# A change to a kernel

A Trainium2 kernel in raw Bass. Each change is traced through the code before it is run; then its result is given, and at the end why.

## The inputs

From the reference program:

~~~python
kernel_name = 'mk_conv_seq_d4_conv_nchw64_r4_9de1a8'
~~~

The reference program's inputs, by name, type and shape:

~~~text
x: float32 [8, 16, 64, 64]
L0_conv_ln_w: float32 [16]
L0_conv_ln_b: float32 [16]
L0_conv_w01: float32 [16, 1, 1, 7]
L0_conv_b01: float32 [16]
L0_conv_w11: float32 [16, 1, 1, 11]
L0_conv_b11: float32 [16]
L0_conv_w21: float32 [16, 1, 1, 21]
L0_conv_b21: float32 [16]
L0_conv_w02: float32 [16, 1, 7, 1]
L0_conv_b02: float32 [16]
L0_conv_w12: float32 [16, 1, 11, 1]
L0_conv_b12: float32 [16]
L0_conv_w22: float32 [16, 1, 21, 1]
L0_conv_b22: float32 [16]
L0_conv_proj_w: float32 [16, 16]
L0_conv_proj_b: float32 [16]
L1_conv_gauss_kernel: float32 [9, 9]
L1_conv_w1: float32 [16, 32]
L1_conv_b1: float32 [32]
L1_conv_w2: float32 [32, 1]
L1_conv_b2: float32 [1]
L2_conv_shift1: float32 [1, 16, 1, 1]
L2_conv_shift2: float32 [1, 16, 1, 1]
L2_conv_weight: float32 [16, 16, 3, 3]
L2_conv_w1: float32 [1, 16, 1, 1]
L2_conv_gamma: float32 [16]
L2_conv_beta: float32 [16]
L2_conv_running_mean: float32 [16]
L2_conv_running_var: float32 [16]
L3_conv_gauss_kernel: float32 [9, 9]
L3_conv_w1: float32 [16, 32]
L3_conv_b1: float32 [32]
L3_conv_w2: float32 [32, 1]
L3_conv_b2: float32 [1]
~~~

## The kernel

This version passes the check below. Parts that the changes do not touch are left out, as marked.

~~~python
from contextlib import ExitStack
import numpy as np
import concourse.bass as bass
from concourse import mybir
F32 = mybir.dt.float32
F32R = mybir.dt.float32r
ALU = mybir.AluOpType
ACT = mybir.ActivationFunctionType
P = 128
B, C, H, W = 8, 16, 64, 64
HEADS = 8
CP = C // HEADS
PIX = H * W
BANK = 512
# ... lines 15 to 20 left out
KG = 9
R = KG // 2
BLK = 8
PADDED = H + 2 * R
CB = W // BLK
RB = H // BLK
QC = 2 * BLK
HIDDEN = 32
HALF = B // 2
# ... lines 30 to 34 left out
VECS = ["ln_w", "ln_b", "proj_b", "shift1", "shift2", "gamma", "beta", "mean", "var", "w1",
        "g1_b1", "g1_b2", "g3_b1", "g3_b2"]
VEC = {name: i for i, name in enumerate(VECS)}
def spread(ap, shape):
    return ap.broadcast_to(list(shape))
def build(nc, d, band, out):
    keep = ExitStack()
    with keep:
        def sb(stack, name, shape):
            return stack.enter_context(nc.sbuf_tensor(name, shape, F32))
        def sem(name):
            return keep.enter_context(nc.semaphore(name))
        ident = sb(keep, "ident", [P, P])
        vec = sb(keep, "vec", [P, len(VECS)])
        pad_a = sb(keep, "pad_a", [P, PADDED, PADDED])
        ps = keep.enter_context(nc.psum_tensor("ps", [P, 8, BANK], F32))
        later = {}
        for name, shape in (("gmask", [P, 2, BLK * BLK]), ("outblk", [P, 2, 64]),
                            ("g1_gband", [P, 2, BLK * BLK]), ("g1_w1", [P, 2, P]), ("g1_w2", [P, 2, 32]),
                            ("g3_gband", [P, 2, BLK * BLK]), ("g3_w1", [P, 2, P]), ("g3_w2", [P, 2, 32]),
                            ("c_weight", [P, TAPS * P])):
# ... lines 56 to 86 left out
        wb = keep.enter_context(nc.sbuf_tensor("wb", [P, TAPS, P], F32R))
# ... lines 88 to 96 left out
        with ExitStack() as g:
            blur(nc, sem, lambda n, s: sb(g, "g3_" + n, s), "g3", later, ident, vec, ps, pad_b, norm, None, out)
def turned_view(lay):
    return lay[:].rearrange("p n b h -> p (n b h)").rearrange("p (m i) -> p m i", i=32)
def l0_norm(nc, sem, sb, d, ident, vec, pad_a, ps, x0, xrow, xcol, toep, onehot, beta,
# ... lines 102 to 144 left out
    with nc.Block() as block:
        @block.sync
        def _(sp):
            xv = d["x"].rearrange("b (n cp) h w -> cp b n (h w)", cp=CP)
            sp.dma_start(centre[:], d["centre"]).then_inc(centre_in, 16)
            for j in range(4):
                cols = slice(j * PIX // 4, (j + 1) * PIX // 4)
                for cp in range(CP):
                    sp.dma_start(x0[64 * cp:64 * cp + 64, cols],
                                 xv[cp].rearrange("b n f -> (b n) f")[:, cols]).then_inc(x_in[j], 16)
            sp.wait_ge(taps_summed, 2)
            sp.dma_start(band, taps[:, 0, :]).then_inc(band_out, 16)
            sp.wait_ge(band_out, 16)
            for t in range(2):
                for k in range(2):
                    src = bass.AP(tensor=band.tensor, offset=t * C * BAND, ap=[[1, W], [BAND, C], [1, W]])
                    part = slice(64 * k, 64 * k + 64) if t == 0 else slice(k, P, 2)
                    sp.dma_start(windows[part, t], src).then_inc(windows_in, 16)
            for name, (t, arrived) in later.items():
                sp.dma_start(t[:], d[name]).then_inc(arrived, 16)
            sp.wait_ge(centred, CHUNKS)
            sp.dma_start(x0[:], d["x"].rearrange("b c h w -> (b c) (h w)")).then_inc(x_again, 16)
# ... lines 167 to 180 left out
        def _(pe):
# ... lines 182 to 190 left out
            for a in range(2):
                pe.wait_ge(xc_copied, 6 + a)
                for q in range(4):
                    pe.wait_ge(squared, 4 * a + q + 1)
                    mm = pe.matmul(ps[32 * q:32 * q + 32, 5 + a, :], meansel[:],
                                   sq[:, BANK * (4 * a + q):BANK * (4 * a + q + 1)], start=True, stop=True)
                mm.then_inc(var_mm, 1)
            for a in range(2):
                pe.wait_ge(xc_copied, 1 + a)
                pe.wait_ge(var_out[a], 1)
                for c in range(4):
                    tr = pe.transpose(ps[:, a, P * c:P * c + P], var_row[:, BANK * a + P * c:BANK * a + P * c + P],
                                      ident[:])
                tr.then_inc(var_turned, 1)
            pe.wait_ge(bias_read, 1)
            for t in range(PXT):
# ... lines 207 to 209 left out
                tr = pe.transpose(ps[:, t // 4, P * (t % 4):P * (t % 4) + P],
                                  wide[:, t].rearrange("p c b n -> p (c b n)"), ident[:])
                if t % 4 == 3:
                    tr.then_inc(rstd_spread, 1)
            for base, lines in ((0, sq[:].rearrange("p (i m) -> p i m", m=P)),
                                (CHUNKS, sq[:].rearrange("p (m i) -> p i m", m=P))):
                for g in range(CHUNKS):
# ... lines 217 to 220 left out
                    for i in range(4):
                        tr = pe.transpose(ps[:, g, P * i:P * i + P], lines[:, 4 * g + i], ident[:])
                    tr.then_inc(turned, 1)
# ... lines 224 to 232 left out
        def _(act):
# ... lines 234 to 238 left out
            for j in range(CHUNKS):
                act.wait_ge(xc_copied, j + 1)
                act.activation(sq[:, j * BANK:(j + 1) * BANK], xc[:, j * BANK:(j + 1) * BANK],
                               ACT.Square).then_inc(squared, 1)
            act.wait_ge(var_mm, 2)
            act.copy(var_row[:, BANK:2 * BANK], ps[:, 6, :]).then_inc(var_out[1], 1)
# ... lines 245 to 249 left out
            for j in range(CHUNKS):
                act.wait_ge(scaled, j + 1)
                act.activation(sq[:, j * BANK:(j + 1) * BANK], xc[:, j * BANK:(j + 1) * BANK],
                               ACT.Identity, bias=vec[:, VEC["ln_b"]:VEC["ln_b"] + 1],
                               scale=vec[:, VEC["ln_w"]:VEC["ln_w"] + 1]).then_inc(normed, 1)
            for lay, base in ((xrow, 0), (xcol, CHUNKS)):
                for g in range(1, CHUNKS, 2):
                    act.wait_ge(turned, base + g + 1)
                    act.copy(turned_out(lay, g), turned_in(g)).then_inc(evac_s, 1)
        @block.vector
        def _(dve):
            dve.wait_ge(taps_in, 16)
            for k in (1, 2):
                if k == 2:
                    dve.wait_ge(taps_summed, 1)
                dve.tensor_tensor(taps[:, 0], taps[:, 0], taps[:, k], ALU.add).then_inc(taps_summed, 1)
            for j in range(CHUNKS):
                dve.wait_ge(centred, j + 1)
                dve.tensor_copy(xc[:, j * BANK:(j + 1) * BANK], ps[:, j, :]).then_inc(xc_copied, 1)
# ... lines 269 to 271 left out
            dve.tensor_copy(var_row[:, 0:BANK], ps[:, 5, :]).then_inc(var_out[0], 1)
            for a in range(2):
                dve.wait_ge(var_turned, a + 1)
                tiles = ps[:, a, :].rearrange("p (c q m) -> p q c m", c=4, q=4)[:, :, :, 0:B]
                dve.tensor_scalar(var[:].rearrange("p (a q c b) -> p a q c b", a=2, q=4, c=4)[:, a], tiles,
                                  LN_EPS, None, ALU.add).then_inc(eps_added, 1)
            dve.wait_ge(rooted, 1)
            dve.reciprocal(rstd[:].rearrange("p t b -> p (t b)"), std[:]).then_inc(rstd_ready, 1)
# ... lines 280 to 282 left out
            for j in range(CHUNKS):
                dve.wait_ge(rstd_spread, j + 1)
                dve.tensor_tensor(xc[:, j * BANK:(j + 1) * BANK], xc[:, j * BANK:(j + 1) * BANK],
                                  ps[:, j, :], ALU.mult).then_inc(scaled, 1)
# ... lines 287 to 290 left out
def l0_conv(nc, sem, sb, ident, onehot, ps, xrow, xcol, toep, projblk, beta, o1c, o2r, rn):
# ... lines 292 to 318 left out
    TENSORS = ((xrow, 1, 0, 0), (o1c, 2, 0, 1), (xcol, 3, 1, 0), (o2r, 0, 1, 1))
    SUM_BANK, NORM_BANK = 6, 7
# ... lines 321 to 331 left out
    with nc.Block() as block:
        @block.tensor
        def _(pe):
            for j in range(JOBS):
# ... lines 336 to 338 left out
                for cp in range(CP):
                    mm = pe.matmul(ps[:, j % 4, 256 * cp:256 * cp + 256], toep[:, t, CP * n + cp, :],
                                   channels(t, n)[:, cp], start=True, stop=True)
                mm.then_inc(conv_mm, 1)
            for j in range(JOBS):
# ... lines 344 to 350 left out
                for i in range(4):
                    mm = pe.transpose(ps[:, j % 4, P * i:P * i + P], turned_view(lay[t])[:, :, 4 * g + i], ident[:])
                mm.then_inc(turn_mm, 1)
            def norm_sums(i, half):
# ... lines 355 to 357 left out
                for m in heads:
                    q = 32 * (m % 4)
                    mm = pe.matmul(ps[q:q + 32, SUM_BANK, :], onehot[:, 2 * TENSORS[i][1] + half, :], sqs[:, m, :],
                                   start=(i == 0 and half == 0), stop=(i == 3 and half == 1))
                mm.then_inc(summed, 1)
            for i, (_, _, t, inner) in enumerate(TENSORS):
                for g in range(CHUNKS):
# ... lines 365 to 372 left out
                    for cp in range(CP):
                        for side in range(2):
                            q = 64 * cp + 32 * side
                            mm = pe.matmul(ps[q:q + 32, j % 4, :],
# ... lines 377 to 379 left out
                    mm.then_inc(proj_mm, 1)
# ... lines 381 to 385 left out
            for k in range(4):
                tr = pe.transpose(ps[:, NORM_BANK, P * k:P * k + P], sums[:, P * k:P * k + P], ident[:])
            tr.then_inc(nsq_mm, 1)
        @block.gpsimd
        def _(pool):
            for i in range(len(TENSORS)):
                pool.wait_ge(proj_out, CHUNKS * (i + 1))
                for m in ON_POOL:
# ... lines 394 to 396 left out
                    pool.tensor_tensor(sqs[:, m, :], src, src, ALU.mult).then_inc(squared_p, 1)
# ... lines 398 to 413 left out
        def _(act):
            def act_square(i, m):
                act.wait_ge(proj_out, CHUNKS * (i + 1))
                if i > 0:
                    act.wait_ge(summed, 2 * (i - 1) + m // 4 + 1)
                act.activation(sqs[:, m, :], TENSORS[i][0][:, m].rearrange("p b h -> p (b h)"),
                               ACT.Square).then_inc(squared_s, 1)
            evacuate(act, act.copy, 1, conv_s, turn_s)
            for i, (_, _, t, _) in enumerate(TENSORS):
                for g in range(CHUNKS):
# ... lines 424 to 427 left out
                    act.activation(biased[:, j % 4, :], ps[:, j % 4, :], ACT.Identity, bias=beta[:, t:t + 1],
                                   scale=1.0).then_inc(proj_biased, 1)
# ... lines 430 to 437 left out
        def _(dve):
# ... lines 439 to 456 left out
            dve.reciprocal(rn[:], root[:]).then_inc(rn_ready, 1)
def l0_attention(nc, sem, sb, ident, ps, o1r, o1c, o2c, o2r, rn, attn_c, attn_r, after):
# ... lines 459 to 465 left out
    V = H + 1
# ... lines 467 to 480 left out
    NORM, SCORE, OUT = (0, 1), (2, 3), ((4, 5), (6, 7))
# ... lines 482 to 484 left out
    def is0(m):
        return isinstance(m, int) and m == 0
    def head(lay, m):
        return lay[:, bass.ds(m, 1)].rearrange("p o b h -> p (o b h)")
    def flat(t):
        return t[:].rearrange("p b h -> p (b h)")
    def spread_norms(pe, m, s, pair):
        if pair == 0:
            pe.wait_ge(rn_head, m + 1)
        for t in (2 * pair, 2 * pair + 1):
            if not (is0(m) and pair == 0):
                pe.wait_ge(unit, 4 * m + t - 1)
            for k in range(4):
                tr = pe.transpose(ps[:, NORM[t % 2], P * k:P * k + P],
                                  spread(rnh[s][:, 4 * t + k:4 * t + k + 1], [P, P]), ident[:])
            tr.then_inc(rn_spread, 1)
    def scores(pe, m, s):
        for t, (q, k) in enumerate(((q1[s], k1), (q2[s], k2))):
            pe.wait_ge(unit, 4 * m + 2 * t + 2)
            for b in range(B):
                for lo, hi in QUAD:
                    mm = pe.matmul(ps[lo:hi, SCORE[t], 64 * b:64 * b + 64], k[:, b, :], q[:, b, :],
                                   start=True, stop=True)
            mm.then_inc(score_mm, 1)
    def outputs(pe, m, s, t):
# ... lines 510 to 513 left out
        for first in range(2):
            for b0 in range(B // 2):
                for i, (b, bank) in enumerate(((b0, OUT[t][0]), (b0 + 4, OUT[t][1]))):
                    lo, hi = QUAD[first ^ i]
                    mm = pe.matmul(ps[lo:hi, bank, V * b0:V * b0 + V], e[t][lo:hi, b, :],
                                   v[s][t][lo:hi, b, :], start=True, stop=True)
        mm.then_inc(av_mm, 1)
# ... lines 521 to 526 left out
    def values(act, m, s):
        for t, src in enumerate((o1c, o2r)):
            if not (isinstance(m, int) and m < 2):
                act.wait_ge(av_mm, 2 * (m - 2) + t + 1)
            act.copy(v[s][t][:, :, 0:H], head(src, m).rearrange("p (b h) -> p b h", b=B)).then_inc(v_head, 1)
    def act_head(act, m, s, more):
        for t in range(2):
            act.wait_ge(score_mm, 2 * m + t + 1)
            act.activation(flat(e[t]), ps[:, SCORE[t], :], ACT.Exp).then_inc(exped, 1)
        if more:
            values(act, m + 1, 1 - s)
    def normalise(dve, m, s, pair):
        dst = ((q1[s], k1), (q2[s], k2))[pair]
        src = ((o2r, o1r), (o1c, o2c))[pair]
        if not (isinstance(m, int) and m < 2):
            dve.wait_ge(attn_out, 2 * (m - 2) + 2)
        for i in range(2):
            t = 2 * pair + i
            dve.wait_ge(rn_spread, 4 * m + t + 1)
            dve.tensor_tensor(flat(dst[i]), head(src[i], m), ps[:, NORM[i], :], ALU.mult).then_inc(unit, 1)
    def finish(dve, m, s, t):
        sums = ps[:, OUT[t][0]:OUT[t][1] + 1, 0:HALF * V].rearrange("p k (b c) -> p k b c", c=V)
        dve.wait_ge(av_mm, 2 * m + t + 1)
        if not is0(m):
            dve.wait_ge(averaged, 2 * m + t - 1)
        dve.reciprocal(rz[t][:].rearrange("p (k b) -> p k b", k=2), sums[:, :, :, H]).then_inc(rz_ready, 1)
        dve.wait_ge(rz_ready, 2 * m + t + 1)
        if not is0(m):
            dve.wait_ge(attn_out, 2 * m + t - 1)
        dve.tensor_tensor(mean[t][:].rearrange("p (k b) h -> p k b h", k=2), sums[:, :, :, 0:H],
                          spread(rz[t][:].rearrange("p (k b) -> p k b", k=2).unsqueeze(3), [P, 2, HALF, H]),
                          ALU.mult).then_inc(averaged, 1)
        dve.wait_ge(averaged, 2 * m + t + 1)
        dst = (attn_c, attn_r)[t][:, :, bass.ds(m, 1), :].rearrange("p b o h -> p b (o h)")
        dve.tensor_tensor(dst, mean[t][:], (q2, q1)[t][s][:], ALU.add).then_inc(attn_out, 1)
# ... lines 562 to 566 left out
    def norms(pool, m, s):
        if not (isinstance(m, int) and m < 2):
            pool.wait_ge(rn_spread, 4 * (m - 1))
        pool.tensor_copy(rnh[s][:], rn[:, bass.ds(16 * m, 16)]).then_inc(rn_head, 1)
# ... lines 571 to 573 left out
    def heads_of(eng, head_steps):
        for m in range(2):
            head_steps(eng, m, m, True)
        with eng.Fori(0, 2) as i:
# ... lines 578 to 585 left out
    with nc.Block() as block:
        @block.tensor
        def _(pe):
            for pair in range(2):
                spread_norms(pe, 0, 0, pair)
# ... lines 591 to 599 left out
        def _(dve):
            for pair in range(2):
                normalise(dve, 0, 0, pair)
# ... lines 603 to 611 left out
def l0_out(sem, sb, vec, ps, x0, x_again, attn_c, attn_r, out_weights, pad, turned):
# ... lines 613 to 621 left out
    rows = attn_r[:].rearrange("p (q b) n h -> p q h (b n)", q=2)
    HALF_H, HALF_W, STRIP = H // 2, W // 2, 16
# ... lines 624 to 626 left out
    def on_tensor(pe, wait_attention):
        def project(g):
            top, left, low, right = corner(g)
            first = top - HALF_H * low
            for q in range(2):
                pe.matmul(ps[64 * q:64 * q + 64, g, :], outblk[:, low, :],
                          turned_c[:, q, left:left + HALF_W, first:first + STRIP].rearrange("p w h -> p h w"),
                          start=True, stop=False)
            for q in range(2):
                mm = pe.matmul(ps[64 * q:64 * q + 64, g, :], outblk[:, right, :],
                               turned_r[:, q, top:top + STRIP, :], start=False, stop=True)
            mm.then_inc(projected, 1)
# ... lines 639 to 646 left out
    def on_vector(dve, wait_attention):
        pb = vec[:, VEC["proj_b"]:VEC["proj_b"] + 1]
        dve.tensor_tensor(bias2[:], pb, pb, ALU.add).then_inc(bias2_ready, 1)
# ... lines 650 to 652 left out
            for q in range(2):
                part = slice(STRIP * j, STRIP * j + STRIP)
                dve.transpose(turned_c[:, q, part], columns[:, q, part]).then_inc(cols_turned, 1)
        def add(g):
            top, left, low, right = corner(g)
            dve.wait_ge(projected, g + 1)
            dve.scalar_tensor_tensor(
                out=pad[:, R + top:R + top + STRIP, R + left:R + left + HALF_W],
                in0=ps[:, g, :].rearrange("p (h w) -> p h w", w=HALF_W), scalar=bias2[:, 0:1],
                in1=x0[:].rearrange("p (h w) -> p h w", w=W)[:, top:top + STRIP, left:left + HALF_W],
                op0=ALU.add, op1=ALU.add).then_inc(added, 1)
        dve.wait_ge(x_again, 16)
        for j in range(4):
            for q in range(2):
                part = slice(STRIP * j, STRIP * j + STRIP)
                dve.transpose(turned_r[:, q, part], rows[:, q, part]).then_inc(rows_turned, 1)
            if j > 0:
                add(2 * j - 2)
                add(2 * j - 1)
        add(CHUNKS - 2)
        add(CHUNKS - 1)
    return on_tensor, on_scalar, on_vector
def blur(nc, sem_, sb, tag, later, ident, vec, ps, pad, norm, to_clear, out, beside=None):
    def sem(name):
        return sem_(f"{tag}_{name}")
    names = (tag + "_w1", tag + "_w2", tag + "_gband", "gmask")
    w1, w2, gband_in, gmask = (later[name][0] for name in names)
    arrived = [later[name][1] for name in names]
# ... lines 681 to 691 stand in the diff
    stats = sb("stats", [P, RB, 6])
    mv = sb("mv", [P, 2])
# ... lines 694 to 699 stand in the diff
    xt_mm = sem("xt_mm")
    xt_out = sem("xt_out")
# ... lines 702 to 711 stand in the diff
    num_turned = sem("num_turned")
    rz_ready = sem("rz_ready")
    mixed = sem("mixed")
    low_mm = sem("low_mm")
    enhanced = sem("enhanced")
    stat = sem("stat")
    tail = sem("tail")
    rooted = sem("rooted")
    finished = [sem(f"finished{k}") for k in range(2)]
    stored = sem("stored")
# ... lines 722 to 774 stand in the diff
            for t in range(2):
# ... lines 776 to 782 stand in the diff
    def pe_turn(pe, r, i):
        pe.wait_ge(num_out, 2 * r + i + 1)
        if i == 1:
            pe.wait_ge(mixed, 2 * r + 1)
        elif not is0(r):
            pe.wait_ge(enhanced, r)
        for k in range(4):
            tr = pe.transpose(ps[:, NT_BANK, P * k:P * k + P], num[i][:, P * k:P * k + P], ident[:])
        tr.then_inc(num_turned, 1)
    def pe_low(pe, r):
        pe.wait_ge(mixed, 2 * r + 2)
        for k in range(4):
            px = mix[:, k].rearrange("p b c -> p (b c)")
# ... lines 796 to 901 stand in the diff
        dve.reciprocal(rz[:], nt[:, :, :, C]).then_inc(rz_ready, 1)
        dve.wait_ge(rz_ready, 2 * r + i + 1)
        if i == 0 and not is0(r):
            dve.wait_ge(low_mm, r)
        dve.tensor_tensor(mix[:, :, HALF * i:HALF * i + HALF, :], nt[:, :, :, 0:C],
                          spread(rz[:].unsqueeze(3), [P, 4, HALF, C]), ALU.mult).then_inc(mixed, 1)
    def dve_enhance(dve, r):
        dve.wait_ge(low_mm, r + 1)
        rows = pad[:, bass.ds(BLK * r + R, BLK), R:R + W].rearrange("p r (k c) -> p r k c", c=BLK)
        low = ps[:, NT_BANK, :].rearrange("p (k r c) -> p r k c", k=CB, r=BLK)
        dve.tensor_tensor(rows, rows, low, ALU.add).then_inc(enhanced, 1)
    def dve_stats(dve, r):
        dve.wait_ge(enhanced, r + 1)
# ... lines 915 to 938 stand in the diff
            row(eng, r, r, Row(r))
# ... lines 940 to 946 stand in the diff
                result[:, j * PIX // 4:(j + 1) * PIX // 4].rearrange("p (h w) -> p h w", w=W))
# ... lines 948 to 953 stand in the diff
                    cols = slice(j * PIX // 4, (j + 1) * PIX // 4)
                    sp.dma_start(out[:, cols], result[:, cols]).then_inc(stored, 16)
# ... lines 956 to 1002 stand in the diff
            if out is not None:
                act.wait_ge(tail, 5)
                for j in range(1, 4, 2):
                    rows, dst = quarter(j)
                    act.activation(dst, rows, ACT.Identity, bias=shift[:, 0:1], scale=norm[:, 1:2])\
# ... lines 1008 to 1013 stand in the diff
                                     in0=gband_in[:].rearrange("p t m -> p (t m)"), scalar=-4.5,
                                     in1=gmask[:].rearrange("p t m -> p (t m)"),
# ... lines 1016 to 1024 stand in the diff
            dve.wait_ge(tail, 1)
            dve.tensor_scalar(std[:, 0:1], mv[:, 1:2], NORM_EPS, None, ALU.add).then_inc(tail, 1)
            dve.wait_ge(rooted, 1)
            dve.reciprocal(norm[:, 1:2], std[:, 1:2]).then_inc(tail, 1)
            dve.tensor_copy(norm[:, 0:1], mv[:, 0:1]).then_inc(tail, 1)
            if out is not None:
                dve.wait_ge(tail, 4)
                dve.scalar_tensor_tensor(out=shift[:], in0=norm[:, 0:1], scalar=-1.0, in1=norm[:, 1:2],
                                         op0=ALU.mult, op1=ALU.mult).then_inc(tail, 1)
                for j in range(0, 4, 2):
                    rows, dst = quarter(j)
                    dve.tensor_scalar(dst, rows, norm[:, 0:1], norm[:, 1:2], ALU.subtract, ALU.mult)\
                        .then_inc(finished[0], 1)
def binary_weights(dve, raw, negative, wb, loaded, ready):
    dve.wait_ge(loaded, 16)
    dve.tensor_scalar(negative[:], raw[:], 0.0, None, ALU.is_lt).then_inc(ready, 1)
    dve.wait_ge(ready, 1)
    dve.scalar_tensor_tensor(out=wb[:].rearrange("p t m -> p (t m)"), in0=raw[:], scalar=0.0,
                             in1=negative[:], op0=ALU.is_gt, op1=ALU.subtract).then_inc(ready, 1)
def binconv(nc, sem_, sb, sbr, vec, ps, wb, norm, pad, pad_to):
    def sem(name):
        return sem_("c_" + name)
    HALO = H + 2
    high = sbr("high", [P, HALO, HALO])
    rest = sbr("rest", [P, HALO, HALO])
    tap1 = sb("tap1", [P, TAPS])
    tapk = sb("tapk", [P, 3, 3])
    colk = sb("colk", [P, 3, 3])
    edge = sb("edge", [P, 3, 3])
    shift_map = sb("shift_map", [P, ROWS + 2, W])
    bn = sb("bn", [P, 4])
    resid = [sb(f"resid{s}", [P, ROWS, W]) for s in range(2)]
    lin = [sb(f"lin{s}", [P, ROWS, W]) for s in range(2)]
# ... lines 1058 to 1068 left out
    col = lambda name: vec[:, VEC[name]:VEC[name] + 1]
    TAP_BANK = 7
    def piece_rows(g):
        return (0 if g == 0 else ROWS * g + 2), ROWS * g + ROWS + 2
    def piece(t, g, off=0):
        first, last = piece_rows(g)
        return t[:, off + first:off + last, off:off + HALO]
    def fresh(g):
        first, last = max(0, piece_rows(g)[0] - 1), min(H, piece_rows(g)[1] - 1)
        return pad[:, R + first:R + last, R:R + W]
    def chunk(t, g):
        return t[:, R + ROWS * g:R + ROWS * g + ROWS, R:R + W]
    with nc.Block() as block:
        @block.tensor
        def _(pe):
            for g in range(CHUNKS):
# ... lines 1085 to 1088 left out
                for t in range(TAPS):
                    dh, dw = t // 3, t % 3
                    for part in (high, rest):
                        mm = pe.matmul(ps[:, g % 4, :], wb[:, t, :],
                                       part[:, ROWS * g + dh:ROWS * g + dh + ROWS, dw:dw + W],
                                       start=(k == 0), stop=(k == 2 * TAPS - 1))
                        k += 1
                mm.then_inc(conv_mm, 1)
                if g == 0:
                    for t in range(TAPS):
                        mm = pe.matmul(ps[:, TAP_BANK, 2 * t:2 * t + 2], wb[:, t, :].bitcast(F32),
                                       vec[:, VEC["shift1"]:VEC["shift1"] + 2], start=True, stop=True)
                    mm.then_inc(tap_mm, 1)
        @block.scalar
        def _(act):
            for g in range(CHUNKS):
                act.wait_ge(normed, g + 1)
                act.copy(piece(high, g), piece(pad, g, R - 1)).then_inc(rounded, 1)
# ... lines 1107 to 1110 left out
        def _(dve):
            def normalise(g):
                dve.tensor_scalar(fresh(g), fresh(g), norm[:, 0:1], norm[:, 1:2], ALU.subtract, ALU.mult)\
                    .then_inc(normed, 1)
            def rest_of(g):
                dve.wait_ge(rounded, g + 1)
                dve.tensor_tensor(piece(rest, g), piece(pad, g, R - 1), piece(high, g).bitcast(F32),
                                  ALU.subtract).then_inc(split, 1)
            dve.tensor_scalar(bn[:, 2:3], col("var"), NORM_EPS, None, ALU.add).then_inc(bn_step, 1)
# ... lines 1120 to 1125 left out
            dve.reciprocal(bn[:, 1:2], bn[:, 3:4]).then_inc(bn_step, 1)
            dve.wait_ge(bn_step, 2)
            dve.tensor_tensor(bn[:, 0:1], bn[:, 1:2], col("gamma"), ALU.mult).then_inc(bn_step, 1)
            dve.wait_ge(bn_step, 3)
            dve.tensor_tensor(bn[:, 2:3], bn[:, 0:1], col("mean"), ALU.mult).then_inc(bn_step, 1)
            dve.scalar_tensor_tensor(out=bn[:, 1:2], in0=col("w1"), scalar=1.0, in1=bn[:, 0:1],
                                     op0=ALU.add, op1=ALU.mult).then_inc(bn_step, 1)
# ... lines 1133 to 1138 left out
            dve.scalar_tensor_tensor(out=tapk[:].rearrange("p r c -> p (r c)"), in0=taps[:, 1],
                                     scalar=col("w1"), in1=tap1[:], op0=ALU.mult, op1=ALU.add)\
                .then_inc(map_step, 1)
            step = 2
            for src, dst in ((lambda i: tapk[:, :, i], lambda i: colk[:, :, i]),
                             (lambda i: colk[:, i, :], lambda i: edge[:, i, :])):
                dve.wait_ge(map_step, step)
                dve.tensor_tensor(dst(0), src(1), src(2), ALU.add).then_inc(map_step, 1)
                dve.tensor_tensor(dst(2), src(0), src(1), ALU.add).then_inc(map_step, 1)
                dve.wait_ge(map_step, step + 2)
                dve.tensor_tensor(dst(1), dst(2), src(2), ALU.add).then_inc(map_step, 1)
# ... lines 1150 to 1153 left out
            dve.tensor_scalar(ef, ef, bn[:, 0:1], bn[:, 2:3], ALU.mult, ALU.add).then_inc(map_step, 1)
            dve.wait_ge(map_step, step + 1)
            first = step + 1
            for rows, cls in ((slice(0, 1), 0), (slice(1, ROWS + 1), 1), (slice(ROWS + 1, ROWS + 2), 2)):
                n = rows.stop - rows.start
                for cols, ccls in ((slice(0, 1), 0), (slice(1, W - 1), 1), (slice(W - 1, W), 2)):
                    dve.tensor_copy(shift_map[:, rows, cols],
                                    spread(edge[:, cls:cls + 1, ccls:ccls + 1], [P, n, cols.stop - cols.start]))\
                        .then_inc(map_step, 1)
            for g in range(CHUNKS):
# ... lines 1164 to 1167 left out
                if g == 0:
                    dve.wait_ge(map_step, first + 9)
# ... lines 1170 to 1172 left out
                dve.tensor_tensor(resid[g % 2][:], chunk(pad, g), shift_map[:, at:at + ROWS], ALU.add)\
# ... lines 1174 to 1178 left out
                dve.scalar_tensor_tensor(out=lin[g % 2][:].rearrange("p r w -> p (r w)"), in0=ps[:, g % 4, :],
                                         scalar=bn[:, 1:2], in1=resid[g % 2][:].rearrange("p r w -> p (r w)"),
                                         op0=ALU.mult, op1=ALU.add).then_inc(lin_ready, 1)
# ... lines 1182 to 1184 left out
def shape_constants():
    ident = np.eye(P, dtype=np.float32)
# ... lines 1187 to 1201 left out
def lay_out(i):
# ... lines 1203 to 1209 left out
    vec = np.zeros((P, len(VECS)), np.float32)
# ... lines 1211 to 1216 left out
    for tag, lay in (("g1", "L1_conv_"), ("g3", "L3_conv_")):
        vec[:, VEC[tag + "_b1"]] = f[lay + "b1"][part % HIDDEN]
        vec[:, VEC[tag + "_b2"]] = f[lay + "b2"][0]
        w1 = np.zeros((P, 2, HALF, HIDDEN), np.float32)
# ... lines 1221 to 1231 left out
    for t in range(2):
        for k, width in enumerate(KW):
            first = W - 1 - width // 2
            taps[t, k, :, first:first + width] = f[f"L0_conv_w{2 - k}{t + 1}"].reshape(C, width)
    a["taps"] = taps.transpose(0, 2, 1, 3).reshape(2 * C, len(KW), BAND)
    one = np.ones(1, np.float32)
# ... lines 1238 to 1269 left out
~~~

## The check

Each version is built for the chip and then run in the instruction-level simulator with its race detector on. The run must end, and the outputs must be finite and agree with the reference within bounds. A version can fail by a data race, a semaphore race, a deadlock, NaN or inf, wrong values, a read of memory that it has not written, or a refusal by the build. The simulator fills memory that was never written with NaN and refuses most reads of bytes that still belong to an earlier tile.

## Change 1, to the kernel above

~~~diff
--- before.py
+++ after.py
@@ -681,11 +681,13 @@
     gband = sb("exponents", [P, 2, BLK * BLK])
     tile = [sb(f"tile{s}", [P, CB, BLK, QC]) for s in range(2)]
     xt = [sb(f"xt{s}", [P, CB, B, 2 * C]) for s in range(2)]
-    hid = [sb(f"hid{i}", [P, CB, BLK, BLK]) for i in range(2)]
-    sm = [sb(f"sm{i}", [P, 4 * B]) for i in range(2)]
+    hid = sb("hid", [P, 2, CB, BLK, BLK])
     relu = sb("relu", [P, P])
+    ks_sq = sb("ks_sq", [P, P])
+    one = sb("one", [P, 1])
+    srow = [sb(f"srow{s}", [P, P]) for s in range(2)]
     scl = [sb(f"scl{s}", [P, 4, B]) for s in range(2)]
-    wgt = [[sb(f"wgt{s}{u}", [P, 2, CB, BLK * BLK]) for u in range(B)] for s in range(2)]
+    wgt = [[sb(f"wgt{s}{k}", [P, 2, 2, CB, BLK * BLK]) for k in range(HALF)] for s in range(2)]
     num = [sb(f"num{s}", [P, BANK]) for s in range(2)]
     rz = sb("rzb", [P, 4, HALF])
     mix = sb("mix", [P, 4, B, C])
@@ -694,6 +696,9 @@
     std = sb("stdb", [P, 2])
     shift = sb("shift", [P, 1])
     result = sb("result", [P, PIX]) if out is not None else None
+    s_dram = nc.dram_tensor(f"{tag}_s_rows", (RB, B, BANK), F32, kind="Internal").ap()
+    BY_DVE, BY_POOL = (0, 1, 4, 5), (2, 3, 6, 7)
+    s_wide = [[sb(f"s_wide{s}{j}", [P, CB, BLK * BLK]) for j in range(len(BY_POOL))] for s in range(2)]
     const_ready = sem("const_ready")
     band_ready = sem("band_ready")
     staged = sem("staged")
@@ -702,10 +707,14 @@
     hid_mm = sem("hid_mm")
     hid_out = sem("hid_out")
     ks_mm = sem("ks_mm")
+    ks_squared = sem("ks_squared")
     ks_turned = sem("ks_turned")
     small = sem("small")
+    s_stored = sem("s_stored")
+    s_in = [[sem(f"s_in{s}{i}") for i in range(2)] for s in range(2)]
     scl_spread = sem("scl_spread")
     logit = sem("logit")
+    logit_p = sem("logit_p")
     weight = sem("weight")
     blurred = sem("blurred")
     num_out = sem("num_out")
@@ -722,53 +731,54 @@
     O_BANK, NT_BANK, XT_BANK, MLP_BANK = 4, 5, 6, 7
     def is0(r):
         return isinstance(r, int) and r == 0
-    def pe_hidden(pe, r, i):
-        if i == 0:
-            if not is0(r):
-                pe.wait_ge(small, 4 * (r - 1) + 2)
-                pe.wait_ge(xt_out, 2 * r)
-        else:
-            pe.wait_ge(hid_out, 2 * r + 1)
+    def slots(r):
+        return list(enumerate(range(B) if is0(r) else BY_DVE))
+    def by_slot(r, v):
+        return v + 1 if is0(r) else 4 * r + 5 + v
+    def weights_of(s, b):
+        return wgt[s][b // 2][:, b % 2]
+    def pe_hidden(pe, r):
+        if not is0(r):
+            pe.wait_ge(xt_out, r)
         rows = bass.ds(BLK * r + R, BLK)
-        pe.matmul(ps[:, MLP_BANK, :], w1[:, i, :], pad[:, rows, R:R + W],
-                  start=True, stop=True).then_inc(hid_mm, 1)
+        for i, bank in enumerate((MLP_BANK, XT_BANK)):
+            mm = pe.matmul(ps[:, bank, :], w1[:, i, :], pad[:, rows, R:R + W], start=True, stop=True)
+        mm.then_inc(hid_mm, 1)
     def pe_ks(pe, r):
-        pe.wait_ge(hid_out, 2 * r + 2)
+        pe.wait_ge(hid_out, r + 1)
         for i in range(2):
             for k in range(4):
-                px = hid[i][:, 2 * k:2 * k + 2].rearrange("p t r c -> p (t r c)")
+                px = hid[:, i, 2 * k:2 * k + 2].rearrange("p t r c -> p (t r c)")
                 mm = pe.matmul(ps[32 * k:32 * k + 32, MLP_BANK, 0:P], w2[:, i, :], px,
                                start=(i == 0), stop=(i == 1))
         mm.then_inc(ks_mm, 1)
-    def pe_ks_turn(pe, r):
-        pe.wait_ge(small, 4 * r + 1)
-        pe.transpose(ps[:, MLP_BANK, P:2 * P], relu[:], ident[:]).then_inc(ks_turned, 1)
-    def pe_xt(pe, g, s, k):
-        bank = (XT_BANK, MLP_BANK)[k]
-        if k == 0:
-            pe.wait_ge(staged, g + 1)
-            if not is0(g):
-                pe.wait_ge(xt_out, 2 * g - 1)
-        else:
-            pe.wait_ge(small, 4 * (RB - 1) + 2 if isinstance(g, int) and g == RB else 4 * g + 2)
-        for j in range(4):
-            cb = 4 * k + j
-            tr = pe.transpose(ps[:, bank, P * j:P * j + P],
+    def pe_ks_turn(pe, r, s):
+        pe.wait_ge(small, 3 * r + 2)
+        pe.transpose(ps[:, MLP_BANK, P:2 * P], srow[s][:], ident[:]).then_inc(ks_turned, 1)
+    def pe_xt(pe, g, s):
+        pe.wait_ge(staged, g + 1)
+        pe.wait_ge(small, 3 * RB if isinstance(g, int) and g == RB else 3 * g + 3)
+        for cb in range(CB):
+            bank = (XT_BANK, MLP_BANK)[cb // 4]
+            tr = pe.transpose(ps[:, bank, P * (cb % 4):P * (cb % 4) + P],
                               tile[s][:, cb].rearrange("p r c -> p (r c)"), ident[:])
         tr.then_inc(xt_mm, 1)
-    def pe_spread(pe, r, s, u):
-        if u == 0:
-            pe.wait_ge(small, 4 * r + 4)
-        if not (is0(r) and u < 4):
-            pe.wait_ge(logit, 8 * r + u - 3)
+    def pe_spread(pe, r, s, v):
+        if v == 0:
+            pe.wait_ge(small, 3 * r + 3)
+        if is0(r):
+            if v >= 4:
+                pe.wait_ge(logit, v - 3)
+        else:
+            pe.wait_ge(logit, 4 * r + 1 + v)
+        b = slots(r)[v][1]
         for k in range(4):
-            tr = pe.transpose(ps[:, u % 4, P * k:P * k + P], spread(scl[s][:, k, u:u + 1], [P, P]),
-                              ident[:])
+            tr = pe.transpose(ps[:, v % 4, P * k:P * k + P], spread(scl[s][:, k, b:b + 1], [P, P]), ident[:])
         tr.then_inc(scl_spread, 1)
     def pe_blur(pe, r, s, i, part):
         if part == 0:
-            pe.wait_ge(weight, 8 * r + 4 * i + 4)
-            pe.wait_ge(xt_out, 2 * r + 4)
+            pe.wait_ge(weight, 4 * r + 2 * i + 2)
+            pe.wait_ge(xt_out, r + 2)
             if not (is0(r) and i == 0):
                 pe.wait_ge(num_out, 2 * r + i)
         for cb in range(4 * part, 4 * part + 4):
@@ -776,7 +786,7 @@
                 for j in range(HALF):
                     b = HALF * i + j
                     mm = pe.matmul(ps[32 * j:32 * j + 32, O_BANK, 64 * cb:64 * cb + 64],
-                                   xt[(s + t) % 2][:, cb, b, :], wgt[s][b][:, t, cb, :],
+                                   xt[(s + t) % 2][:, cb, b, :], weights_of(s, b)[:, t, cb, :],
                                    start=(t == 0), stop=(t == 1))
         if part == 1:
             mm.then_inc(blurred, 1)
@@ -796,106 +806,108 @@
             tr = pe.transpose(ps[:, NT_BANK, P * k:P * k + P], px, ident[:])
         tr.then_inc(low_mm, 1)
     def pe_row(pe, r, s, do):
-        for u in range(B):
-            if u + 2 < B:
-                if do.main:
-                    pe_spread(pe, r, s, u + 2)
-            elif do.next:
-                pe_spread(pe, r + 1, 1 - s, u + 2 - B)
-            if u < 2 and do.first:
-                pe_hidden(pe, 1, u)
-            if u == (2 if do.first else 0) and do.next:
-                pe_ks(pe, r + 1)
-            if u == 1 and do.lag:
-                pe_turn(pe, r - 1, 0)
-                pe_blur(pe, r - 1, 1 - s, 1, 0)
-            if u == (3 if do.first else 2) and do.next:
-                pe_ks_turn(pe, r + 1)
-            if u == 2 and do.lag:
-                pe_blur(pe, r - 1, 1 - s, 1, 1)
-            if u == 4 and do.main:
-                pe_xt(pe, r + 1, 1 - s, 0)
-                pe_xt(pe, r + 1, 1 - s, 1)
-            if u == 5 and do.lag:
-                pe_turn(pe, r - 1, 1)
-            if u == 6:
-                if do.after_next:
-                    pe_hidden(pe, r + 2, 0)
-                if do.main:
-                    pe_blur(pe, r, s, 0, 0)
-            if u == 7:
-                if do.after_next:
-                    pe_hidden(pe, r + 2, 1)
-                if do.lag:
-                    pe_low(pe, r - 1)
-                if do.main:
-                    pe_blur(pe, r, s, 0, 1)
-    def act_hidden(act, r, i):
-        act.wait_ge(hid_mm, 2 * r + i + 1)
+        if do.first:
+            for v in range(4, B):
+                pe_spread(pe, 0, 0, v)
+        if do.lag:
+            pe_blur(pe, r - 1, 1 - s, 1, 0)
+            pe_turn(pe, r - 1, 0)
+        if do.next:
+            pe_ks_turn(pe, r + 1, 1 - s)
+        if do.lag:
+            pe_blur(pe, r - 1, 1 - s, 1, 1)
+        if do.next:
+            pe_spread(pe, r + 1, 1 - s, 0)
+            pe_spread(pe, r + 1, 1 - s, 1)
+        if do.main:
+            pe_xt(pe, r + 1, 1 - s)
+        if do.lag:
+            pe_turn(pe, r - 1, 1)
+        if do.main:
+            pe_blur(pe, r, s, 0, 0)
+        if do.next:
+            pe_spread(pe, r + 1, 1 - s, 2)
+        if do.after_next:
+            pe_hidden(pe, r + 2)
+        if do.main:
+            pe_blur(pe, r, s, 0, 1)
+        if do.lag:
+            pe_low(pe, r - 1)
+        if do.next:
+            pe_spread(pe, r + 1, 1 - s, 3)
+        if do.after_next:
+            pe_ks(pe, r + 2)
+    def act_hidden(act, r):
+        act.wait_ge(hid_mm, r + 1)
         if not is0(r):
             act.wait_ge(ks_mm, r)
-        act.activation(hid[i][:].rearrange("p k r c -> p r k c"),
-                       ps[:, MLP_BANK, :].rearrange("p (r k c) -> p r k c", r=BLK, k=CB), ACT.Relu,
-                       bias=vec[:, VEC[tag + "_b1"]:VEC[tag + "_b1"] + 1], scale=1.0).then_inc(hid_out, 1)
-    def act_xt(act, g, s, k):
-        act.wait_ge(xt_mm, 2 * g + k + 1)
+        for i, bank in enumerate((MLP_BANK, XT_BANK)):
+            ins = act.activation(hid[:, i].rearrange("p k r c -> p r k c"),
+                                 ps[:, bank, :].rearrange("p (r k c) -> p r k c", r=BLK, k=CB), ACT.Relu,
+                                 bias=vec[:, VEC[tag + "_b1"]:VEC[tag + "_b1"] + 1], scale=1.0)
+        ins.then_inc(hid_out, 1)
+    def act_square(act, r):
+        act.wait_ge(small, 3 * r + 1)
+        act.activation(ks_sq[:], relu[:], ACT.Square, bias=one[:, 0:1], scale=20.0).then_inc(ks_squared, 1)
+    def act_xt(act, g, s):
+        act.wait_ge(xt_mm, g + 1)
         if not (isinstance(g, int) and g < 2):
             act.wait_ge(blurred, 2 * (g - 1))
-        act.copy(xt[s][:, 4 * k:4 * k + 4, :, 0:C],
-                 ps[:, (XT_BANK, MLP_BANK)[k], :].rearrange("p (k b m) -> p k b m", k=4, b=B)).then_inc(xt_out, 1)
-    def act_weight(act, r, s, u):
-        act.wait_ge(logit, 8 * r + u + 1)
-        w = wgt[s][u][:].rearrange("p t k m -> p (t k m)")
+        act.copy(xt[s][:, :, :, 0:C], ps[:, XT_BANK:MLP_BANK + 1, :].rearrange("p h (k b m) -> p (h k) b m", k=4, b=B))\
+            .then_inc(xt_out, 1)
+    def act_weight(act, r, s, pair):
+        if is0(r):
+            act.wait_ge(logit, 2 * pair + 2)
+        elif pair % 2 == 0:
+            act.wait_ge(logit, by_slot(r, pair + 1))
+        else:
+            act.wait_ge(logit_p, 4 * r + pair - 5 + 2)
+        w = wgt[s][pair][:].rearrange("p b t k m -> p (b t k m)")
         act.activation(w, w, ACT.Exp).then_inc(weight, 1)
-    def act_num(act, r, i):
-        act.wait_ge(blurred, 2 * r + i + 1)
+    def act_row(act, r, s, do):
+        if do.next and not do.first:
+            act_square(act, r + 1)
+        if do.main:
+            act_weight(act, r, s, 0 if do.first else 1)
+        if do.next and do.first:
+            act_square(act, r + 1)
+        if do.main:
+            act_weight(act, r, s, 1 if do.first else 0)
+            act_xt(act, r + 1, 1 - s)
+            act_weight(act, r, s, 2 if do.first else 3)
+        if do.after_next:
+            act_hidden(act, r + 2)
+        if do.main:
+            act_weight(act, r, s, 3 if do.first else 2)
+    def dve_relu(dve, r):
+        dve.wait_ge(ks_mm, r + 1)
         if not is0(r):
-            act.wait_ge(num_turned, 2 * r + i - 1)
-        act.copy(num[i][:], ps[:, O_BANK, :]).then_inc(num_out, 1)
-    def act_row(act, r, s, do):
-        for u in range(B):
-            if do.main:
-                act_weight(act, r, s, u)
-            if u < 2 and do.first:
-                act_hidden(act, 1, u)
-            if u == 3 and do.lag:
-                act_num(act, r - 1, 1)
-            if u == 4 and do.main:
-                act_xt(act, r + 1, 1 - s, 0)
-                act_xt(act, r + 1, 1 - s, 1)
-            if u == 6 and do.after_next:
-                act_hidden(act, r + 2, 0)
-            if u == 7:
-                if do.after_next:
-                    act_hidden(act, r + 2, 1)
-                if do.main:
-                    act_num(act, r, 0)
-    def dve_small(dve, r, s, k):
-        flat = scl[s][:].rearrange("p k b -> p (k b)")
-        if k == 0:
-            dve.wait_ge(ks_mm, r + 1)
-            if not is0(r):
-                dve.wait_ge(ks_turned, r)
-            dve.tensor_scalar(relu[:], ps[:, MLP_BANK, 0:P], vec[:, VEC[tag + "_b2"]:VEC[tag + "_b2"] + 1],
-                              0.0, ALU.add, ALU.max).then_inc(small, 1)
-            return
-        dve.wait_ge(small, 4 * r + k)
-        if k == 1:
-            dve.wait_ge(ks_turned, r + 1)
-            ks = ps[:, MLP_BANK, P:2 * P].rearrange("p (k m) -> p k m", k=4)[:, :, 0:B]
-            dve.tensor_scalar(sm[0][:].rearrange("p (k b) -> p k b", k=4), ks, 20.0, 1.0, ALU.mult, ALU.add).then_inc(small, 1)
-        if k == 2:
-            dve.tensor_tensor(sm[1][:], sm[0][:], sm[0][:], ALU.mult).then_inc(small, 1)
-        if k == 3:
-            dve.reciprocal(flat, sm[1][:]).then_inc(small, 1)
-    def dve_logit(dve, r, s, u):
-        dve.wait_ge(scl_spread, 8 * r + u + 1)
+            dve.wait_ge(ks_squared, r)
+        dve.tensor_scalar(relu[:], ps[:, MLP_BANK, 0:P], vec[:, VEC[tag + "_b2"]:VEC[tag + "_b2"] + 1],
+                          0.0, ALU.add, ALU.max).then_inc(small, 1)
+    def dve_inverse(dve, r, s):
+        dve.wait_ge(ks_squared, r + 1)
+        if not (isinstance(r, int) and r < 3):
+            dve.wait_ge(s_stored, 64 * (r - 2))
+        dve.reciprocal(srow[s][:], ks_sq[:]).then_inc(small, 1)
+    def dve_scale(dve, r, s):
+        dve.wait_ge(ks_turned, r + 1)
+        ks = ps[:, MLP_BANK, P:2 * P].rearrange("p (k m) -> p k m", k=4)[:, :, 0:B]
+        dve.tensor_copy(scl[s][:], ks).then_inc(small, 1)
+    def dve_logit(dve, r, s, v):
+        dve.wait_ge(scl_spread, by_slot(r, v))
+        b = slots(r)[v][1]
         if not (isinstance(r, int) and r < 2):
-            dve.wait_ge(blurred, 2 * r + u // 4 - 3)
+            dve.wait_ge(blurred, 2 * r + b // 4 - 3)
         shape = [P, 2, CB, BLK * BLK]
-        s_in = ps[:, u % 4, :].rearrange("p (k m) -> p k m", k=CB).unsqueeze(1)
-        dve.tensor_tensor(wgt[s][u][:], spread(gband[:].unsqueeze(2), shape), spread(s_in, shape),
+        s_in_ps = ps[:, v % 4, :].rearrange("p (k m) -> p k m", k=CB).unsqueeze(1)
+        dve.tensor_tensor(weights_of(s, b), spread(gband[:].unsqueeze(2), shape), spread(s_in_ps, shape),
                           ALU.mult).then_inc(logit, 1)
+    def dve_num(dve, r, i):
+        dve.wait_ge(blurred, 2 * r + i + 1)
+        if not is0(r):
+            dve.wait_ge(num_turned, 2 * r + i - 1)
+        dve.tensor_copy(num[i][:], ps[:, O_BANK, :]).then_inc(num_out, 1)
     def dve_mix(dve, r, i):
         nt = ps[:, NT_BANK, :].rearrange("p (k b m) -> p k b m", k=4, b=HALF)
         dve.wait_ge(num_turned, 2 * r + i + 1)
@@ -915,24 +927,65 @@
         dve.bn_stats(stats[:, bass.ds(r, 1), :].rearrange("p o s -> p (o s)"),
                      pad[:, bass.ds(BLK * r + R, BLK), R:R + W]).then_inc(stat, 1)
     def dve_row(dve, r, s, do):
-        for u in range(B):
-            if do.main:
-                dve_logit(dve, r, s, u)
-            if u == 0 and do.lag2:
-                dve_enhance(dve, r - 2)
-            if u == 1 and do.lag2:
-                dve_stats(dve, r - 2)
-            if 1 < u < 5 and do.next:
-                dve_small(dve, r + 1, 1 - s, u - 2)
-                if u == 4:
-                    dve_small(dve, r + 1, 1 - s, 3)
-            if u == 2 and do.lag:
-                dve_mix(dve, r - 1, 0)
-            if u == 6 and do.lag:
-                dve_mix(dve, r - 1, 1)
+        if do.first:
+            dve_logit(dve, 0, 0, 0)
+            dve_logit(dve, 0, 0, 1)
+            dve_relu(dve, 1)
+            dve_logit(dve, 0, 0, 2)
+            dve_logit(dve, 0, 0, 3)
+            dve_inverse(dve, 1, 1)
+            dve_logit(dve, 0, 0, 4)
+            dve_scale(dve, 1, 1)
+            for v in range(5, B):
+                dve_logit(dve, 0, 0, v)
+            dve_num(dve, 0, 0)
+            return
+        if do.next:
+            dve_relu(dve, r + 1)
+        if do.main:
+            dve_logit(dve, r, s, 0)
+        if do.next:
+            dve_inverse(dve, r + 1, 1 - s)
+        if do.main:
+            dve_logit(dve, r, s, 1)
+        if do.next:
+            dve_scale(dve, r + 1, 1 - s)
+        dve_mix(dve, r - 1, 0)
+        dve_num(dve, r - 1, 1)
+        if do.main:
+            dve_logit(dve, r, s, 2)
+            dve_logit(dve, r, s, 3)
+        dve_mix(dve, r - 1, 1)
+        if do.main:
+            dve_num(dve, r, 0)
+        dve_enhance(dve, r - 1)
+        dve_stats(dve, r - 1)
+    def pool_stage(pool, g, s):
+        if not (isinstance(g, int) and g < 2):
+            pool.wait_ge(xt_mm, g - 1)
+        for odd in range(2):
+            cols = pad[:, bass.ds(BLK * g, BLK), BLK * odd:BLK * odd + W]
+            ins = pool.tensor_copy(tile[s][:].rearrange("p (k o) r c -> p o k r c", o=2)[:, odd],
+                                   cols.rearrange("p r (k c) -> p k r c", c=QC))
+        ins.then_inc(staged, 1)
+    def pool_logit(pool, r, s, j):
+        b = BY_POOL[j]
+        if j % 2 == 0:
+            pool.wait_ge(s_in[s][j // 2], 16 * r + 16 * s)
+        if not (isinstance(r, int) and r < 2):
+            pool.wait_ge(blurred, 2 * r + b // 4 - 3)
+        shape = [P, 2, CB, BLK * BLK]
+        pool.tensor_tensor(weights_of(s, b), spread(gband[:].unsqueeze(2), shape),
+                           spread(s_wide[s][j][:].unsqueeze(1), shape), ALU.mult).then_inc(logit_p, 1)
+    def pool_row(pool, r, s, do):
+        if do.main and not do.first:
+            for j in range(len(BY_POOL)):
+                pool_logit(pool, r, s, j)
+        if do.next:
+            pool_stage(pool, r + 2, s)
     class Row:
         def __init__(self, r):
-            self.first, self.main, self.lag, self.lag2 = r == 0, r < RB, 0 < r <= RB, r > 1
+            self.first, self.main, self.lag = r == 0, r < RB, 0 < r <= RB
             self.next, self.after_next = r + 1 < RB, r + 2 < RB
     def rows_of(eng, row):
         for r in range(2):
@@ -940,7 +993,7 @@
         with eng.Fori(0, 2) as i:
             for p in range(2):
                 row(eng, 2 * i + 2 + p, p, Row(2))
-        for r in range(RB - 2, RB + 2):
+        for r in range(RB - 2, RB + 1):
             row(eng, r, r % 2, Row(r))
     def quarter(j):
         return (pad[:, R + 16 * j:R + 16 * j + 16, R:R + W],
@@ -948,6 +1001,16 @@
     with nc.Block() as block:
         @block.sync
         def _(sp):
+            for r in range(1, RB):
+                sp.wait_ge(small, 3 * r + 2)
+                for k in range(4):
+                    sp.dma_start(s_dram[r, :, P * k:P * k + P], srow[r % 2][32 * k:32 * k + B, :]).then_inc(s_stored, 16)
+                sp.wait_ge(s_stored, 64 * r)
+                for j, b in enumerate(BY_POOL):
+                    if r >= 3:
+                        sp.wait_ge(logit_p, 4 * (r - 3) + j + 1)
+                    row = bass.AP(tensor=s_dram.tensor, offset=(r * B + b) * BANK, ap=[[0, P], [1, BANK]])
+                    sp.dma_start(s_wide[r % 2][j][:].rearrange("p k m -> p (k m)"), row).then_inc(s_in[r % 2][j // 2], 16)
             if out is not None:
                 for j in range(4):
                     sp.wait_ge(finished[j % 2], j // 2 + 1)
@@ -956,47 +1019,38 @@
                 sp.wait_ge(stored, 16 * 4)
         @block.gpsimd
         def _(pool):
-            def stage(g, s):
-                if not (isinstance(g, int) and g < 2):
-                    pool.wait_ge(xt_mm, 2 * (g - 1))
-                for odd in range(2):
-                    cols = pad[:, bass.ds(BLK * g, BLK), BLK * odd:BLK * odd + W]
-                    ins = pool.tensor_copy(tile[s][:].rearrange("p (k o) r c -> p o k r c", o=2)[:, odd],
-                                           cols.rearrange("p r (k c) -> p k r c", c=QC))
-                ins.then_inc(staged, 1)
-            stage(0, 0)
+            pool_stage(pool, 0, 0)
             for s in range(2):
                 pool.memset(xt[s][:, :, :, C:2 * C], 0.0).then_inc(const_ready, 1)
             pool.wait_ge(const_ready, 2)
             for s in range(2):
                 pool.memset(xt[s][:, :, :, C:C + 1], 1.0).then_inc(const_ready, 1)
-            stage(1, 1)
-            with pool.Fori(0, 3) as i:
-                for p in range(2):
-                    stage(2 * i + 2 + p, p)
-            stage(RB, 0)
+            pool_stage(pool, 1, 1)
+            pool.wait_ge(band_ready, 2)
+            rows_of(pool, pool_row)
             if to_clear is not None:
                 pool.memset(to_clear[:], 0.0).then_inc(sem("cleared"), 1)
         @block.tensor
         def _(pe):
             for a in arrived:
                 pe.wait_ge(a, 16)
-            pe_hidden(pe, 0, 0)
-            pe_hidden(pe, 0, 1)
+            pe_hidden(pe, 0)
             pe_ks(pe, 0)
-            pe_xt(pe, 0, 0, 0)
-            pe_ks_turn(pe, 0)
-            pe_spread(pe, 0, 0, 0)
-            pe_spread(pe, 0, 0, 1)
-            pe_xt(pe, 0, 0, 1)
+            pe_ks_turn(pe, 0, 0)
+            for v in range(4):
+                pe_spread(pe, 0, 0, v)
+            pe_xt(pe, 0, 0)
+            pe_hidden(pe, 1)
+            pe_ks(pe, 1)
             pe.wait_ge(const_ready, 4)
             rows_of(pe, pe_row)
         @block.scalar
         def _(act):
-            act_hidden(act, 0, 0)
-            act_hidden(act, 0, 1)
-            act_xt(act, 0, 0, 0)
-            act_xt(act, 0, 0, 1)
+            act.wait_ge(band_ready, 1)
+            act_hidden(act, 0)
+            act_square(act, 0)
+            act_xt(act, 0, 0)
+            act_hidden(act, 1)
             rows_of(act, act_row)
             act.wait_ge(tail, 2)
             act.activation(std[:, 1:2], std[:, 0:1], ACT.Sqrt).then_inc(rooted, 1)
@@ -1008,6 +1062,7 @@
                         .then_inc(finished[1], 1)
         @block.vector
         def _(dve):
+            dve.memset(one[:], 1.0).then_inc(band_ready, 1)
             for a in arrived:
                 dve.wait_ge(a, 16)
             dve.scalar_tensor_tensor(out=gband[:].rearrange("p t m -> p (t m)"),
@@ -1016,9 +1071,10 @@
                                      op0=ALU.mult, op1=ALU.add).then_inc(band_ready, 1)
             if beside is not None:
                 beside(dve)
-            for k in range(4):
-                dve_small(dve, 0, 0, k)
-            dve.wait_ge(band_ready, 1)
+            dve_relu(dve, 0)
+            dve_inverse(dve, 0, 0)
+            dve_scale(dve, 0, 0)
+            dve.wait_ge(band_ready, 2)
             rows_of(dve, dve_row)
             dve.wait_ge(stat, RB)
             dve.bn_aggr(mv[:], stats[:].rearrange("p r s -> p (r s)")).then_inc(tail, 1)
~~~

### Trace

1. Hunks in order.
- Allocations: `hid` becomes one tensor, `sm` goes. `ks_sq`, `one`, `srow[2]` are added, and `wgt` is regrouped in pairs of b.
- `s_dram`, `BY_DVE`, `BY_POOL`, `s_wide[2][4]` are added.
- New semaphores: `ks_squared`, `s_stored`, `s_in[2][2]`, `logit_p`.
- PE helpers: hidden uses banks 7 and 6 together, ks_turn transposes `srow`, xt does both banks, spread goes by slot. Blur has new thresholds.
- `pe_row`, ACT, DVE and Pool rows are rewritten, num moves to DVE, and Pool takes b 2,3,6,7 from row 1 on.
- `rows_of` ends at RB. SP gains the DRAM round trip. Prologues change, and `band_ready` now reaches 2.

2. Space. wgt is 2·8·4096 B before and 2·4·8192 B after; hid is 4096 B both times. New: s_wide 16384, srow 1024, ks_sq 512, one 4; sm frees 256. In g3: wgt 65536, xt 16384, result 16384, s_wide 16384, tile 8192, hid 4096, num 4096, mix 2048 and about 3.1 KB small, so near 136 KB. Two pads add 41472, weights and wb 9216, other constants near 5.2 KB: about 192 KB of the about 208 KiB the Trainium skill's SBUF page leaves usable. Lines 88 to 96 are unseen, but about 20 KB is slack.

3. Is the value the same? Before: 1/(20·relu+1)² after transposing. Now `act_square` gives (20·relu+1)² with bias `one`, `dve_inverse` inverts it, PE transposes, `dve_scale` copies. Each value is at least 1, so the reciprocal is finite. `srow[32k+b, j]` goes to `s_dram[r, b, 128k+j]`; the PE path gives ps[:,128k+j] = scl[j,k,b]. Both index cb·64+m in 512, so s_wide agrees with the spread.

4. `small` is 3 per row: relu 3r+1, inverse 3r+2, scale 3r+3. act_square waits 3r+1, ks_turn and SP 3r+2, spread and xt 3r+3. For g=8, xt waits 24, the last value. `relu` reuse waits `ks_squared, r`. `ks_sq` is rewritten only after small 3r+1, which includes inverse(r-1).

5. Slots. Row 0 makes 8 logits, later rows 4: by_slot(1,0)=9, by_slot(7,3)=36. Spread waits 4r+1+v: r=1,v=0 waits 5, row 0's v=4 in bank 0; r=2,v=3 waits 12, row 1's v=3. Banks 0 to 3 are protected. scl[s] of r-2 was read before the last logit of r-2, which precedes scale(r) on DVE.

6. Weights. Pair 1 waits logit_p 4r-2: r=1 gives 2 (b 2,3). Pair 3 waits 4r: r=1 gives 4. Pairs 0 and 2 wait by_slot(r,1) and by_slot(r,3), covering b 0,1 and 4,5. ACT order is 0,1,2,3 in row 0 and 1,0,3,2 later, so `weight` at 4r+2 covers b 0..3 and at 4r+4 all. Reuse waits blurred 2r-3+b//4: r=2,b=6 waits 2, blur(0,1) finished.

7. SP round trip. Four stores add 64 and SP waits 64r before reading, a full count. The next row's stores come only after that, so DVE's `64 * (r - 2)` cannot be met by partial counts of another row. srow[1] at r=3 waits 64. srow[0] at r=2 replaces row 0's data, which was read only by PE, closed by scale(0)'s ks_turned wait.
s_in: two DMAs add 32 per row. Row 1 waits 32, row 2 32, row 3 64, row 7 128: exact. Can row r+2's increments arrive before row r's wait? Its DMA j waits for logit_p 4(r-1)+j+1, issued after that wait. That same line guards s_wide: r=3,j=0 waits 1, row 1's first product.

8. Banks 6 and 7. hidden(r) waits xt_out r, so act_xt(r-1) has read both; scale(r-1) finished before spread(r-1,0), earlier on PE. ks(r) waits hid_out r+1, incremented by the second activation; ScalarE is strict FIFO by the Trainium skill. xt(g) follows ks(g), so bank 6 was read. Row 7's xt(8) has no hidden before it: is xt(7) evacuated? Row 6's blur part 0 waits `xt_out, r + 2` = 8. Closed. act_xt's `(h k)` merges strides 512 and 128·4, legal; reading several PSUM banks is allowed on trn2.

9. Banks 4 and 5. num order is (0,0),(0,1),(1,0),(1,1), matching num_out 2r+i+1. num[i] reuse waits num_turned 2r+i-1, the turn of the previous row. turn(r,0) waits enhanced r, turn(r,1) waits mixed 2r+1, low waits 2r+2. rz rewrites are ordered through num_turned and low_mm.

10. Start-up cycle? PE: hidden(0), ks(0), ks_turn(0), four spreads, xt(0), hidden(1). The latter waits xt_out 1, and ACT reaches xt(0) after square(0). Then hidden(1), ks(1). Row 0: spreads 4..7 wait logits 1..4; DVE makes 1,2, relu(1), 3,4, then inverse(1), which needs square(1), after ACT weight 0 (logit 2). scale(1) needs ks_turn(1), after spread 7. spread(1,0) and (1,1) wait logits 5 and 6, which DVE makes. xt(1), xt_out 2, blur follow. No cycle.

11. Middle row r=3. blur(2,1) needs row 2 weights and num(2,0), both from row 2. ks_turn(4) needs inverse(4), fed by ACT's first step. scale(4) follows ks_turn, then spreads and xt(4). mix(2,0) follows turn(2,0); num(2,1) follows blur(2,1,1), ahead of turn(2,1). ACT weight 1 needs Pool products; Pool needs row 3 data, stored since row 2's inverse(3), and blurred 4 for its second half, already met. xt_out 5, blur, hidden(5), mix(2,1), low(2), enhance(2) follow. Open.

12. End. Row 7: no next; logits, mix(6), num(7,0). Row 8: DVE mix(7,0), num(7,1), mix(7,1), enhance, stats; PE blur, turn, blur, turn, low. ACT and Pool do nothing. stat reaches 8; Pool staged 8 in row 6.

13. Pad in place. enhance(r) writes rows 8r+4..8r+11; stage(r) and stage(r+1) read these before. Enhance waits low, which follows blur, which waits xt_out r+2, hence xt(r+1) and its stage. Tile slots: stage(g) waits xt_mm g-1.

14. First reads. `one` is written before band_ready 1, which ACT awaits; gband before 2, which Pool and DVE await. Pool touches only SBUF. Semaphores grow by 14; the full count cannot be formed, and neither can the builder's treatment of `dram_tensor(...).ap()`.

15. Weighing: no fault stands. The riskiest access is the SP broadcast into s_wide while Pool reads the slot, closed by `sp.wait_ge(logit_p, 4 * (r - 3) + j + 1)` and the exact s_in counts. The forecast is a pass, with residual doubt on the unseen parts and semaphore total.

Verdict before the run: it passes the check (chance of passing: 86 in 100).

### Result

The version passed the check. It also gave the right result on a Trainium2 chip.

## Why change 1 passed

A near version failed with a semaphore race:

~~~text
SemaphoreRace: SP (I-2282) increments semaphore 189:g1_s_in0 from 16 to 32 and is not ordered after Pool (I-2372)'s wait for it >= 16, which can be met by SP (I-2272) (incremented it to 16) and also by this update: on hardware the wait may pass after either.
~~~

From that version to this one:

~~~diff
--- before.py
+++ after.py
@@ -702,5 +702,4 @@
     const_ready = sem("const_ready")
     band_ready = sem("band_ready")
-    one_set = sem("one_set")
     staged = sem("staged")
     xt_mm = sem("xt_mm")
@@ -713,5 +712,5 @@
     small = sem("small")
     s_stored = sem("s_stored")
-    s_in = [sem(f"s_in{j}") for j in range(len(BY_POOL))]
+    s_in = [[sem(f"s_in{s}{i}") for i in range(2)] for s in range(2)]
     scl_spread = sem("scl_spread")
     logit = sem("logit")
@@ -972,5 +971,6 @@
     def pool_logit(pool, r, s, j):
         b = BY_POOL[j]
-        pool.wait_ge(s_in[j], 16 * r)
+        if j % 2 == 0:
+            pool.wait_ge(s_in[s][j // 2], 16 * r + 16 * s)
         if not (isinstance(r, int) and r < 2):
             pool.wait_ge(blurred, 2 * r + b // 4 - 3)
@@ -1011,5 +1011,5 @@
                         sp.wait_ge(logit_p, 4 * (r - 3) + j + 1)
                     row = bass.AP(tensor=s_dram.tensor, offset=(r * B + b) * BANK, ap=[[0, P], [1, BANK]])
-                    sp.dma_start(s_wide[r % 2][j][:].rearrange("p k m -> p (k m)"), row).then_inc(s_in[j], 16)
+                    sp.dma_start(s_wide[r % 2][j][:].rearrange("p k m -> p (k m)"), row).then_inc(s_in[r % 2][j // 2], 16)
             if out is not None:
                 for j in range(4):
@@ -1027,5 +1027,5 @@
                 pool.memset(xt[s][:, :, :, C:C + 1], 1.0).then_inc(const_ready, 1)
             pool_stage(pool, 1, 1)
-            pool.wait_ge(band_ready, 1)
+            pool.wait_ge(band_ready, 2)
             rows_of(pool, pool_row)
             if to_clear is not None:
@@ -1047,5 +1047,5 @@
         @block.scalar
         def _(act):
-            act.wait_ge(one_set, 1)
+            act.wait_ge(band_ready, 1)
             act_hidden(act, 0)
             act_square(act, 0)
@@ -1063,5 +1063,5 @@
         @block.vector
         def _(dve):
-            dve.memset(one[:], 1.0).then_inc(one_set, 1)
+            dve.memset(one[:], 1.0).then_inc(band_ready, 1)
             for a in arrived:
                 dve.wait_ge(a, 16)
@@ -1075,5 +1075,5 @@
             dve_inverse(dve, 0, 0)
             dve_scale(dve, 0, 0)
-            dve.wait_ge(band_ready, 1)
+            dve.wait_ge(band_ready, 2)
             rows_of(dve, dve_row)
             dve.wait_ge(stat, RB)
~~~

The easiest place to break is the `s_in` handshake between SP's broadcasts and Pool's products. SP issues row 2's broadcasts without waiting for any of Pool's products, since `if r >= 3` guards only later rows, and it never waits on `s_in` itself.

In the near version each `s_in[j]` was shared by both parities, with `pool.wait_ge(s_in[j], 16 * r)`. The message shows SP's 16 to 32 increment unordered with Pool's wait for 16. The first two increments of that semaphore are row 1's and row 2's broadcasts for j = 0. The Trainium skill's DMA page says completion is not FIFO per issuing engine and that a later DMA's early completions can fill the count, so Pool could read `s_wide[1][0]` before it had landed.

Here `s_in[r % 2][j // 2]` separates the parities. Within a pair the wait is for both DMAs together: 32, 32, 64, 64 for rows 1 to 4 and 128 for row 7. The next increment on that semaphore comes two rows later, behind `sp.wait_ge(logit_p, 4 * (r - 3) + j + 1)`. For r = 3, j = 0 that needs Pool's first product of row 1, issued after Pool's wait. The deciding rule comes from the message, its hardware reason from the skill page.

The trace in hindsight. The forecast was right. Step 7 decided it: the totals 32, 32, 64 and 128, and the `logit_p` wait that holds row r+2's increments behind row r's wait, both recount correctly. It did not ask what happens with rows r and r+1, which the parity index settles. Step 2's space total and step 14's semaphore total and `dram_tensor(...).ap()` rested on left-out lines or the builder; the pass settles that these fit and build. Step 11 ended "Open" and the completed run closes it.

To carry over. When DMAs from successive rows signal a consumer, check that each increment that the wait does not count is ordered after that wait or after the increments that it counts; a double-buffered target needs its semaphore split by slot if the issuer can run one row ahead without either order.
